# A change to a kernel

A Trainium2 kernel in raw Bass. Each change is traced through the code before it is run; then its result is given, and at the end why.

## The inputs

From the reference program:

~~~python
kernel_name = 'mk_audio_tower_d1_tok_audfeat256_r4_e3303e'
~~~

The reference program's inputs, by name, type and shape:

~~~text
x: float32 [32, 1, 10240]
L0_tok_conv0_w: float32 [128, 1, 10]
L0_tok_conv0_b: float32 [128]
L0_tok_conv1_w: float32 [128, 128, 8]
L0_tok_conv1_b: float32 [128]
L0_tok_conv2_w: float32 [128, 128, 4]
L0_tok_conv2_b: float32 [128]
L0_tok_conv3_w: float32 [128, 128, 4]
L0_tok_conv3_b: float32 [128]
L0_tok_n0_w: float32 [128]
L0_tok_n0_b: float32 [128]
L0_tok_n1_w: float32 [128]
L0_tok_n1_b: float32 [128]
L0_tok_n2_w: float32 [128]
L0_tok_n2_b: float32 [128]
L0_tok_n3_w: float32 [128]
L0_tok_n3_b: float32 [128]
L0_tok_n4_w: float32 [128]
L0_tok_n4_b: float32 [128]
L0_tok_mlp_w1: float32 [128, 512]
L0_tok_mlp_b1: float32 [512]
L0_tok_mlp_w2: float32 [512, 512]
L0_tok_mlp_b2: float32 [512]
L0_tok_mlp_w3: float32 [512, 1]
L0_tok_mlp_b3: float32 [1]
L0_attn_W_qkv: float32 [64, 192]
L0_attn_b_qkv: float32 [192]
L0_attn_W_out: float32 [64, 64]
L0_attn_b_out: float32 [64]
L0_ffn_route_id: int32 [64]
L0_ffn_Wi: float32 [128, 64]
L0_ffn_bi: float32 [128]
L0_ffn_Wr: float32 [2, 16, 128, 128]
L0_ffn_br: float32 [2, 16, 128]
L0_ffn_Ws: float32 [2, 1, 128, 128]
L0_ffn_bs: float32 [2, 1, 128]
L0_ffn_Wo: float32 [64, 128]
L0_ffn_bo: float32 [64]
~~~

## The kernel

This version passes the check below. Parts that the changes do not touch are left out, as marked.

~~~python
from contextlib import ExitStack
import numpy as np
import concourse.bass as bass
from concourse import mybir
F32 = mybir.dt.float32
F32R = mybir.dt.float32r
I32 = mybir.dt.int32
ALU = mybir.AluOpType
ACT = mybir.ActivationFunctionType
AX = mybir.AxisListType.X
B, L = 32, 10240
C = 128
GB = 4
NG = B // GB
T0, T1, T2, T3 = 2048, 512, 256, 128
PH = 8
NW = T0 // PH
TAPS0, STRIDE0, PAD0 = 10, 5, 3
KX = TAPS0 * PH
KQ = KX + PH
HP = PH // 2
K0 = KQ + 1
N = 2 * NW
W1P = T1 // 2 + 2
W2P = T2 + 2
DM = 512
MC = DM // C
TN = T3 // 2
D = 64
TOPK = T3 // 2
RG = 2
NR = GB * RG
TOK = 64
E = 16
EPS, TEMP = 1e-5, 1e-5
NEG = -3.0e38
IDENT, TRI, SHIFT, MEANS, ONES = 0, 128, 256, 384, 512
RAMP = 640
PHASE = RAMP + TN + 1
SAME = PHASE + PH
HALF = SAME + KQ
ROWNO = HALF + 32
HIGHW = ROWNO + 1
LOWW = HIGHW + HP
LOWROW = LOWW + HP
NCONST = LOWROW + 1
CEN = TAPS0 + 4
GAIN, OFFS = CEN, CEN + 5
MB1, MB2, MW3 = CEN + 10, CEN + 14, CEN + 18
BS, BI, B3 = CEN + 22, CEN + 24, CEN + 25
NVEC = CEN + 26
def at(group, per, k):
    i, off = group
    c = off * per + k
    return c if i is None else i * per + c
def build(nc, a):
    with ExitStack() as ctx:
        def sb(name, shape, dt=F32):
            return ctx.enter_context(nc.sbuf_tensor(name, shape, dt))
        def ps(name):
            return ctx.enter_context(nc.psum_tensor(name, [128, 512], F32))
        def sem(name):
            return ctx.enter_context(nc.semaphore(name))
# ... lines 64 to 103 left out
        KINDS = (1, 2, 3, 4)
        WIDE = {1: 512, 2: 512, 3: 512, 4: GB * TN}
# ... lines 106 to 156 left out
        pF, pC = ps("pF"), [ps(f"pC{n}") for n in range(3)]
# ... lines 158 to 170 left out
        s_xg, s_xs, s_xr, s_xp = sem("x_halves_loaded"), sem("x_scaled"), sem("x_rounded"), sem("x_parts")
        s_c0, s_h0h, s_h0l, s_pad0 = sem("conv0"), sem("h0_high"), sem("h0_low"), sem("h0_pads")
        s_c1, s_c2, s_c3 = sem("conv1"), sem("conv2"), sem("conv3")
        s_conv = {1: s_c1, 2: s_c2, 3: s_c3}
        s_pad1, s_pad2 = sem("h1_pads"), sem("h2_pads")
        ns = {n: {x: sem(f"n{n}_{x}") for x in ("y", "sq", "var", "eps", "rstd", "rb", "z", "act", "hi", "lo")}
              for n in KINDS}
        PER = {1: 4, 2: 2, 3: 1, 4: 1}
        s_ft, s_fsum, s_fmean, s_ftc = sem("fT"), sem("f_sum"), sem("f_mean"), sem("fT_centred")
        s_m1, s_g1, s_g1h, s_g1l = sem("mlp1"), sem("gelu1"), sem("gelu1_high"), sem("gelu1_low")
        s_m2, s_g2, s_g2sum, s_m3, s_exp3, s_sig = sem("mlp2"), sem("gelu2"), sem("gelu2_summed"), sem("mlp3"), sem("exp3"), sem("sigmoid")
        s_tot, s_impn, s_cum, s_over, s_wm = sem("total"), sem("imp_normed"), sem("cumsum"), sem("over"), sem("wmat_product")
        s_wmat, s_pool, s_hb = sem("wmat"), sem("pooled"), sem("h_plus_bout")
        s_ln, s_lr, s_lx, s_lxp, s_lxt = ({n: sem(f"ln{n}_{x}") for n in (1, 2)}
                                          for x in ("stats", "rstd", "x", "xT_product", "xT"))
        s_qkvp, s_q, s_v, s_sp, s_s = (sem(x) for x in ("qkv_product", "queries", "v", "score_product", "scores"))
        s_top, s_sm, s_e, s_etp, s_et = (sem(x) for x in ("topk", "masked", "exp", "expT_product", "expT"))
        s_op, s_ha = sem("attn_product"), sem("attn_added")
        s_hc = sem("ha_plus_bo")
        s_fp, s_u, s_res, s_out, s_wr = (sem(x) for x in ("ffn_product", "ffn_relu", "result", "stored", "experts_loaded"))
        s_chain = {x: sem(f"chain_{x}") for x in ("sigmoid", "total", "over", "ln1", "ln2", "mask", "den")}
        SMALL = [(wqkvt[:, :, :], a["wqkvt"]), (wout[:, :], a["wout"]), (bout[:, :], a["bout"]),
                 (wi[:, :], a["wi"]), (ws[:, :, :], a["ws"]), (brt[:, :, :], a["brt"]), (wo[:, :], a["wo"]),
# ... lines 194 to 201 left out
        PRE, FIRST = (None, 0), (None, 1)
        LOOPS = NG - 3
        def nxt(group):
            return group[0], group[1] + 1
# ... lines 206 to 209 left out
            def pair(group, k, src):
                i, off = group
                return src[off * 2 + k:off * 2 + k + 1] if i is None else src[bass.ds(i * 2 + (off * 2 + k), 1)]
# ... lines 213 to 280 left out
        def _(pe):
            def mm(out, lhs, rhs, start=True, stop=True):
                return nc.tensor.matmul(out, lhs, rhs, start=start, stop=stop)
# ... lines 284 to 289 left out
            def fold_attention():
                pe.wait_ge(s_small, 16 * len(SMALL))
                mm(pT[0][0:D + 1, 0:D + 1], wqkvt[:, 0, :], wqkvt[:, 1, :])
                mm(pT[1][0:D + 1, 0:D], wqkvt[:, 2, :], wout[:, :]).then_inc(s_setup, 1)
            def quad_form(group, k):
                pe.wait_ge(s_x[k], at(group, 16, 16))
                if not (group is PRE and k == 0):
                    pe.wait_ge(s_xs, at(group, 4, 2 * k))
                mm(pF[0:KQ, :], gram[:, :], xt[k][:, :]).then_inc(s_quad, 1)
            def var0(group, k):
                pe.wait_ge(s_quadx, at(group, 2, k + 1))
                for b in range(4):
                    m = mm(pF[:, PH * b:PH * b + PH], xt[k][:, 128 * b:128 * b + 128],
                           cst[0:KQ, PHASE:PHASE + PH])
                m.then_inc(s_var0, 1)
# ... lines 305 to 312 left out
            def split3(out, wh, wl, xhi, xlo, first=True, last=True):
                mm(out, wh, xhi, first, False)
                mm(out, wh, xlo, False, False)
                return mm(out, wl, xhi, False, last)
            def conv0(group, k, js, before):
                for j in js:
                    if j in (0, HP):
                        pe.wait_ge(s_xp, at(group, 4, 2 * k + j // HP + 1))
                    if j >= 3:
                        pe.wait_ge(s_h0l, at(group, 2 * PH, PH * k + j - 2))
                    elif before and before[j]:
                        n, value = before[j]
                        pe.wait_ge(ns[n]["z"], value)
                    mm(pC[j % 3][:, :], w0h[:, j % HP, :], xp[:, j // HP, :], True, False)
                    mm(pC[j % 3][:, :], w0l[:, j % HP, :], xp[:, j // HP, :], False, True).then_inc(s_c0, 1)
            def conv1(group, k, r, taps):
                if group is PRE and k == r == 0 and taps[0] == 0:
                    pe.wait_ge(s_wcl, 1)
                if r == 0 and taps[0] == 0:
                    pe.wait_ge(s_h0l, at(group, 2 * PH, PH * k + PH))
                    pe.wait_ge(s_pad0, at(group, 2, k + 1))
                for t in taps:
                    p = 4 * r - 2 + t
                    o = 1 + p // PH
                    m = split3(pC[r][:, :], wch[:, t, :], wcl[:, t, :], h0[:, 0, p % PH, :, o:o + NW],
                               h0[:, 1, p % PH, :, o:o + NW], t == 0, t == 7)
                if taps[-1] == 7:
                    m.then_inc(s_c1, 1)
            def conv2(group, k, front):
                if group is PRE and k == 0:
                    pe.wait_ge(s_wcl, 2)
                pe.wait_ge(ns[1]["lo"], at(group, 4, 2 * k + 2))
                pe.wait_ge(s_pad1, at(group, 2, k + 1))
                if front:
                    pe.wait_ge(s_h0l, at(front[0], 2 * PH, PH * front[1] + 6))
                for t in range(4):
                    r, o = (t + 1) % 2, (0 if t == 0 else 2 if t == 3 else 1)
                    m = split3(pC[2][:, :], wch[:, 8 + t, :], wcl[:, 8 + t, :], h1[:, 0, r, :, o:o + T2],
                               h1[:, 1, r, :, o:o + T2], t == 0, t == 3)
                m.then_inc(s_c2, 1)
            def var(n, group, idx, buf=0, blocks=4, bank=None):
                bank = bank or var_bank[n][buf]
                pe.wait_ge(ns[n]["sq"], at(group, PER[n], idx))
                for b in range(blocks):
                    m = mm(bank[:, b:b + 1], sq[n][buf][:, 128 * b:128 * b + 128], cst[:, ONES:ONES + 1])
                m.then_inc(ns[n]["var"], 1)
            def spread(n, group, idx, bank, blocks=4):
                pe.wait_ge(ns[n]["rstd"], at(group, PER[n], idx))
                for b in range(blocks):
                    m = mm(bank[:, 128 * b:128 * b + 128], rstd[n][:, b:b + 1].to_broadcast([128, 128]), ident)
                m.then_inc(ns[n]["rb"], 1)
            def conv3(group, gc, bank=pM[0]):
                pe.wait_ge(ns[2]["lo"], at(group, 2, 2))
                pe.wait_ge(s_pad2, at(group, 2, 2))
                if gc:
                    pe.wait_ge(ns[4]["z"], at(gc, 1, 1))
                for t in range(4):
                    m = split3(bank[:, :], wch[:, 12 + t, :], wcl[:, 12 + t, :], h2[:, 0, :, t:t + 2 * T3 - 1:2],
                               h2[:, 1, :, t:t + 2 * T3 - 1:2], t == 0, t == 3)
                m.then_inc(s_c3, 1)
            def f_transposes(group, gc=None):
                pe.wait_ge(ns[3]["act"], at(group, 1, 1))
                if gc:
                    pe.wait_ge(ns[4]["z"], at(gc, 1, 1))
                for b in range(GB):
                    m = nc.tensor.transpose(pM[1][:, 128 * b:128 * b + 128], f[:, 128 * b:128 * b + 128], ident)
                m.then_inc(s_ft, 1)
# ... lines 380 to 401 left out
            def mlp3(group):
                pe.wait_ge(s_g2sum, at(group, MC, MC))
                for b in range(GB):
                    m = mm(pM[0][:, b:b + 1], g2sum[:, 128 * b:128 * b + 128], cst[:, ONES:ONES + 1])
                m.then_inc(s_m3, 1)
            def total(group):
                pe.wait_ge(s_sig, at(group, 1, 1))
                mm(pM[1][:, 0:GB], cst[:, ONES:ONES + 128], imp[:, :]).then_inc(s_tot, 1)
            def cumsum(group):
                pe.wait_ge(s_impn, at(group, 1, 1))
                mm(pM[1][:, 0:GB], cst[:, TRI:TRI + 128], impn[:, :]).then_inc(s_cum, 1)
            def shares(group):
                pe.wait_ge(s_over, at(group, 1, 1))
                mm(pM[0][:, 0:GB * TN], cst[:, SHIFT:SHIFT + 128], diff[:, :, :]).then_inc(s_wm, 1)
# ... lines 416 to 420 left out
            def x_transposes(group, banks=pT):
                wait_apart(pe, s_lx[1], at(group, 1, 1))
                for b in range(GB):
                    m = nc.tensor.transpose(banks[0][0:D, 128 * b:128 * b + 128], lx[:, b, :], ident)
                m.then_inc(s_lxp[1], 1)
            def qkv(group, gd, banks=pT):
                pe.wait_ge(s_lxt[1], at(group, 1, 1))
                if gd:
                    pe.wait_ge(s_res, at(gd, 1, 1))
                mm(banks[1][0:D + 1, :], wqk[:, :], lxt[:, :]).then_inc(s_qkvp, 1)
                for b in range(GB):
                    m = mm(banks[0][:, D * b:D * b + D], lxt[:, 128 * b:128 * b + 128], wvo[:, :])
                m.then_inc(s_qkvp, 1)
            def scores(group, banks=pT):
                pe.wait_ge(s_q, at(group, 1, 1))
                for b in range(GB):
                    w = slice(128 * b, 128 * b + 128)
                    m = mm(banks[1][:, w], qT[:, w], lxt[:, w])
                m.then_inc(s_sp, 1)
            def e_transposes(group):
                pe.wait_ge(s_e, at(group, 1, 1))
                for b in range(GB):
                    m = nc.tensor.transpose(pT[0][:, 128 * b:128 * b + 128], e[:, b, :], ident)
                m.then_inc(s_etp, 1)
            def attend(group):
                pe.wait_ge(s_et, at(group, 1, 1))
                for b in range(GB):
                    m = mm(pT[0][:, D * b:D * b + D], eT[:, b, :], v[:, b, :])
                m.then_inc(s_op, 1)
            def x2_transposes(group):
                wait_apart(pe, s_lx[2], at(group, 1, 1))
                for b in range(GB):
                    m = nc.tensor.transpose(pT[1][0:D, 128 * b:128 * b + 128], l2x[:, b, :], ident)
                m.then_inc(s_lxp[2], 1)
            def ffn_in(group):
                pe.wait_ge(s_lxt[2], at(group, 1, 1))
                mm(pT[0][:, :], wi[:, :], l2t[:, :]).then_inc(s_fp, 1)
            def ffn_layer(group, l):
                i, off = group
                if l == 0:
                    pe.wait_ge(s_wr, at(group, 16 * NR, 16 * NR))
                wait_apart(pe, s_u, at(group, 3, l + 1))
                p = pT[1 - l]
                hot = onehot[:, off * NR:off * NR + NR] if i is None else onehot[:, bass.ds(i * NR + off * NR, NR)]
                hot = hot.unsqueeze(2).to_broadcast([E, NR, TOK])
                mm(p[:, :], brl[:, l, :], hot, True, False)
                for n in range(NR):
                    w = slice(TOK * n, TOK * n + TOK)
                    nc.tensor.matmul(p[:, w], wr[:, n, l, :], u[l][:, w], start=False, stop=False,
                                     skip_group_check=True)
                mm(p[:, :], brh[:, l, :], hot, False, True).then_inc(s_fp, 1)
            def ffn_out(group):
                pe.wait_ge(s_u, at(group, 3, 3))
                for b in range(GB):
                    m = mm(pT[1][:, D * b:D * b + D], u[2][:, 128 * b:128 * b + 128], wo[:, :])
                m.then_inc(s_fp, 1)
            def middle_last(gb, gc, gd):
                conv2(gb, 1, None)
                mlp3(gc)
                e_transposes(gd)
                total(gc)
                var(2, gb, 2)
                attend(gd)
                cumsum(gc)
                spread(2, gb, 2, pC[2])
                shares(gc)
                pool(gc)
                conv3(gb, None, late3)
                x2_transposes(gd)
                var(4, gc, 1, blocks=2)
                ffn_in(gd)
                var(3, gb, 1, bank=late3)
                spread(4, gc, 1, pM[0], 2)
                spread(3, gb, 1, late3)
                ffn_layer(gd, 0)
                f_transposes(gb, gc)
                mlp1(gb, (0, 1))
                ffn_layer(gd, 1)
                mlp1(gb, (2, 3))
                ffn_out(gd)
                x_transposes(gc)
                qkv(gc, gd)
                mlp2(gb, (0,))
                scores(gc)
                mlp2(gb, (1, 2, 3))
            def tail_last(gc, gd):
                mlp3(gc)
                total(gc)
                cumsum(gc)
                shares(gc)
                pool(gc)
                var(4, gc, 1, blocks=2)
                spread(4, gc, 1, pM[0], 2)
                e_transposes(gd)
                x_transposes(gc, lateT)
                attend(gd)
                qkv(gc, None, lateT)
                scores(gc, lateT)
                x2_transposes(gd)
                ffn_in(gd)
                ffn_layer(gd, 0)
                ffn_layer(gd, 1)
                ffn_out(gd)
            def body(gf, gb, gc, gd):
                ng = gf and nxt(gf)
                before = gb and ((1, at(gb, 4, 3)), (1, at(gb, 4, 4)), (2, at(gb, 2, 1)))
                if gf: conv0(gf, 0, (0,), before)
                if gf: conv0(gf, 0, (1, 2), before)
                if gf: quad_form(gf, 1)
                if gf is PRE: fold_attention()
                if gc: mlp3(gc)
                if gf: conv0(gf, 0, (3, 4, 5), None)
                if gc: total(gc)
                if gd: e_transposes(gd)
                if gf: conv0(gf, 0, (6, 7), None)
                if gf: var0(gf, 1)
                if gc: cumsum(gc)
                if gd: attend(gd)
                if gb: conv2(gb, 1, gf and (gf, 0))
                if gc: shares(gc)
                if gf: conv1(gf, 0, 0, range(0, 4))
                if gb: var(2, gb, 2)
                if gf: conv1(gf, 0, 0, range(4, 8))
                if gd: x2_transposes(gd)
                if gc: pool(gc)
                if gf: spread0(gf, 1, 0)
                if gb: spread(2, gb, 2, pC[2])
                if gc: var(4, gc, 1, blocks=2)
                if gf: conv1(gf, 0, 1, range(0, 4))
                if gf: spread0(gf, 1, 1)
                if gd: ffn_in(gd)
                if gf: var(1, gf, 1, 0)
                if gf: conv1(gf, 0, 1, range(4, 8))
                if gc: spread(4, gc, 1, pM[0], 2)
                if gf: spread(1, gf, 1, pC[0])
                if gd: ffn_layer(gd, 0)
                if gb: conv3(gb, gc)
                if gf: var(1, gf, 2, 1)
                if gd: ffn_layer(gd, 1)
                if gf: spread(1, gf, 2, pC[1])
                if gb: var(3, gb, 1)
                if gd: ffn_out(gd)
                before = gf and ((1, at(gf, 4, 1)), (1, at(gf, 4, 2)), gb and (2, at(gb, 2, 2)))
                if gf: conv0(gf, 1, (0, 1, 2), before)
                if gf: quad_form(ng, 0)
                if gc: x_transposes(gc)
                if gf: conv0(gf, 1, (3,), None)
                if gb: spread(3, gb, 1, pM[0])
                if gf: conv0(gf, 1, (4, 5), None)
                if gc: qkv(gc, gd)
                if gb: f_transposes(gb)
                if gf: conv0(gf, 1, (6, 7), None)
                if gc: scores(gc)
                if gf: var0(ng, 0)
                if gf: conv2(gf, 0, (gf, 1))
                if gb: mlp1(gb, (0, 1))
                if gf: conv1(gf, 1, 0, range(0, 4))
                if gb: mlp1(gb, (2, 3))
                if gf: conv1(gf, 1, 0, range(4, 8))
                if gf: var(2, gf, 1)
                if gf: spread0(ng, 0, 0)
                if gb: mlp2(gb, (0,))
                if gf: conv1(gf, 1, 1, range(0, 4))
                if gf: spread0(ng, 0, 1)
                if gf: spread(2, gf, 1, pC[2])
                if gf: var(1, gf, 3, 0)
                if gb: mlp2(gb, (1,))
                if gf: conv1(gf, 1, 1, range(4, 8))
                if gb: mlp2(gb, (2,))
                if gf: spread(1, gf, 3, pC[0])
                if gf: var(1, gf, 4, 1)
                if gb: mlp2(gb, (3,))
                if gf: spread(1, gf, 4, pC[1])
            pe.wait_ge(s_dset, 6)
            quad_form(PRE, 0)
            var0(PRE, 0)
            spread0(PRE, 0, 0)
            spread0(PRE, 0, 1)
            pe.wait_ge(s_dset, 9)
            pe.wait_ge(s_w0l, 1)
            body(PRE, None, None, None)
            pe.wait_ge(s_rest, 3)
            body(FIRST, PRE, None, None)
            body((None, 2), FIRST, PRE, None)
            with pe.Fori(0, LOOPS) as i:
                body((i, 3), (i, 2), (i, 1), (i, 0))
            middle_last((None, NG - 1), (None, NG - 2), (None, NG - 3))
            tail_last((None, NG - 1), (None, NG - 2))
            body(None, None, None, (None, NG - 1))
        @block.scalar
        def _(sc):
            def do(out, in_, func, **k):
                return nc.scalar.activation(out, in_, func, **k)
            def relu0(group, k, js):
                for j in js:
                    sc.wait_ge(s_c0, at(group, 2 * PH, PH * k + j + 1))
                    do(h0[:, 0, j, :, 1:1 + NW], pC[j % 3][:, :].rearrange("p (b w) -> p b w", b=2), ACT.Relu)\
                        .then_inc(s_h0h, 1)
            def squares(n, group, idx, src, buf=0, cols=512):
                sc.wait_ge(s_pool if n == 4 else s_conv[n], at(group, PER[n], idx))
                nb = len(y[n])
                if n < 3 and not (group[0] is None and group[1] * PER[n] + idx <= nb):
                    sc.wait_ge(ns[n]["lo"], at(group, PER[n], idx - nb))
                bias = {} if n == 4 else {"bias": cen[:, TAPS0 + n:TAPS0 + n + 1]}
                do(y[n][buf][:, 0:cols], src, ACT.Identity, **bias).then_inc(ns[n]["y"], 1)
                do(sq[n][buf][:, 0:cols], src, ACT.Square, **bias).then_inc(ns[n]["sq"], 1)
            def relu(n, group, idx, cols=512):
                sc.wait_ge(ns[n]["z"], at(group, PER[n], idx))
                x = y[n][(idx - 1) % len(y[n])][:, 0:cols]
                do(x, x, ACT.Relu, bias=vec[:, OFFS + n:OFFS + n + 1],
                   scale=vec[:, GAIN + n:GAIN + n + 1]).then_inc(ns[n]["act"], 1)
            def gelu1(group, ms):
                for m in ms:
                    sc.wait_ge(s_m1, at(group, MC, m + 1))
                    if m >= 2:
                        sc.wait_ge(s_g1l, at(group, MC, m - 1))
                    do(g1[m % 2][:, :], pM[m % 2][:, :], ACT.Gelu, bias=vec[:, MB1 + m:MB1 + m + 1]).then_inc(s_g1, 1)
            def gelu2(group, ms):
                for m in ms:
                    sc.wait_ge(s_m2, at(group, MC, m + 1))
                    do(g2[:, m, :], pM[m % 2][:, :], ACT.Gelu, bias=vec[:, MB2 + m:MB2 + m + 1]).then_inc(s_g2, 1)
            def exp3(group):
                sc.wait_ge(s_m3, at(group, 1, 1))
                do(sig[:, 0, :], pM[0][:, 0:GB], ACT.Exp, bias=neg3[:, :], scale=-1.0).then_inc(s_exp3, 1)
            def x_rows(group, second, banks=pT):
                sc.wait_ge(s_lxp[1 + second], at(group, 1, 1))
                do((l2t if second else lxt)[0:D, :], banks[second][0:D, :], ACT.Copy).then_inc(s_lxt[1 + second], 1)
            def q_rows(group, banks=pT):
                sc.wait_ge(s_qkvp, at(group, 2, 1))
                do(qT[:, :], banks[1][0:D + 1, :], ACT.Copy).then_inc(s_q, 1)
            def v_rows(group, banks=pT):
                sc.wait_ge(s_qkvp, at(group, 2, 2))
                do(v[:, :, :], banks[0][:, 0:GB * D].rearrange("p (b d) -> p b d", b=GB), ACT.Copy).then_inc(s_v, 1)
            def copy_scores(group, banks=pT):
                sc.wait_ge(s_sp, at(group, 1, 1))
                do(s[:, :, :], banks[1][:, :].rearrange("p (b d) -> p b d", b=GB), ACT.Copy, scale=float(D) ** -0.5)\
                    .then_inc(s_s, 1)
            def exps(group):
                sc.wait_ge(s_sm, at(group, 1, 1))
                for b in range(GB):
                    x = do(e[:, b, :], s[:, b, :], ACT.Exp, bias=nmax[:, b:b + 1], accum_out=den[:, b:b + 1])
                x.then_inc(s_e, 1)
            def e_rows(group):
                sc.wait_ge(s_etp, at(group, 1, 1))
                do(eT[:, :, :], pT[0][:, :].rearrange("p (b d) -> p b d", b=GB), ACT.Copy).then_inc(s_et, 1)
            def ffn_relu(group, l):
                sc.wait_ge(s_fp, at(group, 4, l + 1))
                b = vec[:, BI:BI + 1] if l == 0 else vec[:, BS + l - 1:BS + l]
                do(u[l][:, :], pT[l % 2][:, :], ACT.Relu, bias=b).then_inc(s_u, 1)
            def middle_last(gb, gc, gd):
                exps(gd)
                relu(1, gb, 4)
                squares(2, gb, 2, pC[2][:, :])
                exp3(gc)
                e_rows(gd)
                relu(2, gb, 2)
                squares(4, gc, 1, pM[1][:, 0:GB * TN], cols=GB * TN)
                x_rows(gd, 1)
                squares(3, gb, 1, late3[:, :])
                ffn_relu(gd, 0)
                relu(4, gc, 1, GB * TN)
                relu(3, gb, 1)
                ffn_relu(gd, 1)
                gelu1(gb, (0, 1))
                ffn_relu(gd, 2)
                gelu1(gb, (2, 3))
                x_rows(gc, 0)
                q_rows(gc)
                v_rows(gc)
                gelu2(gb, (0,))
                copy_scores(gc)
                gelu2(gb, (1, 2, 3))
            def tail_last(gc, gd):
                exp3(gc)
                squares(4, gc, 1, pM[1][:, 0:GB * TN], cols=GB * TN)
                exps(gd)
                relu(4, gc, 1, GB * TN)
                e_rows(gd)
                x_rows(gc, 0, lateT)
                q_rows(gc, lateT)
                v_rows(gc, lateT)
                copy_scores(gc, lateT)
                x_rows(gd, 1)
                for l in range(3):
                    ffn_relu(gd, l)
            def body(gf, gb, gc, gd):
                ng = gf and nxt(gf)
                if gd: exps(gd)
                if gf: relu0(gf, 0, (0, 1, 2))
                if gb: relu(1, gb, 4)
                if gc: exp3(gc)
                if gf: relu0(gf, 0, (3, 4, 5))
                if gd: e_rows(gd)
                if gf: relu0(gf, 0, (6, 7))
                if gb: squares(2, gb, 2, pC[2][:, :])
                if gd: x_rows(gd, 1)
                if gf: squares(1, gf, 1, pC[0][:, :], 0)
                if gc: squares(4, gc, 1, pM[1][:, 0:GB * TN], cols=GB * TN)
                if gb: relu(2, gb, 2)
                if gd: ffn_relu(gd, 0)
                if gc: relu(4, gc, 1, GB * TN)
                if gf: squares(1, gf, 2, pC[1][:, :], 1)
                if gf: relu(1, gf, 1)
                if gd: ffn_relu(gd, 1)
                if gb: squares(3, gb, 1, pM[0][:, :])
                if gd: ffn_relu(gd, 2)
                if gf: relu(1, gf, 2)
                if gf: relu0(gf, 1, (0, 1, 2))
                if gc: x_rows(gc, 0)
                if gb: relu(3, gb, 1)
                if gf: relu0(gf, 1, (3, 4, 5))
                if gc: q_rows(gc)
                if gc: v_rows(gc)
                if gf: relu0(gf, 1, (6, 7))
                if gc: copy_scores(gc)
                if gf: squares(2, gf, 1, pC[2][:, :])
                if gb: gelu1(gb, range(MC))
                if gf: squares(1, gf, 3, pC[0][:, :], 0)
                if gb: gelu2(gb, (0,))
                if gf: relu(2, gf, 1)
                if gb: gelu2(gb, (1,))
                if gf: squares(1, gf, 4, pC[1][:, :], 1)
                if gf: relu(1, gf, 3)
                if gb: gelu2(gb, (2, 3))
            def conv_high(n):
                sc.wait_ge(s_wcc, n + 1)
                t = slice(CT1 * n, CT1 * n + CT1)
                do(wch[:, t, :], wc_raw[:, t, :], ACT.Copy).then_inc(s_wch, 1)
            sc.wait_ge(s_const, 32)
            conv_high(0)
            conv_high(1)
            body(PRE, None, None, None)
            body(FIRST, PRE, None, None)
            body((None, 2), FIRST, PRE, None)
            with sc.Fori(0, LOOPS) as i:
                body((i, 3), (i, 2), (i, 1), (i, 0))
            middle_last((None, NG - 1), (None, NG - 2), (None, NG - 3))
            tail_last((None, NG - 1), (None, NG - 2))
            body(None, None, None, (None, NG - 1))
        @block.vector
        def _(ve):
            V = nc.vector
            count = [0]
            def step(ins):
                count[0] += 1
                ins.then_inc(s_dset, 1)
                ve.wait_ge(s_dset, count[0])
            def split(hi, lo, x):
                step(V.tensor_copy(hi, x))
                step(V.tensor_tensor(lo, x, hi.bitcast(F32), ALU.subtract))
            ve.wait_ge(s_const, 32)
            step(V.tensor_copy(w0gain[:, KQ:K0], vec[:, OFFS:OFFS + 1]))
            ve.wait_ge(s_setup, 1)
            step(V.tensor_tensor(cen[:, :], vec[:, 0:CEN], pM[0][:, 0:CEN], ALU.subtract))
            step(V.tensor_copy(w0rep[:, :].rearrange("p (t j) -> p t j", j=PH),
                               cen[:, 0:TAPS0 + 1].unsqueeze(2).to_broadcast([128, TAPS0 + 1, PH])))
            for d in range(2):
                step(V.tensor_scalar(w0gain[:, KQ // 2 * d:KQ // 2 * (d + 1)].rearrange("p (t j) -> p t j", j=HP),
                                     cen[:, 0:TAPS0 + 1].unsqueeze(2).to_broadcast([128, TAPS0 + 1, HP]),
                                     vec[:, GAIN:GAIN + 1], None, ALU.mult))
            ve.wait_ge(s_setup, 2)
            step(V.tensor_tensor(gram[:, :], pF[0:KQ, 0:KQ], cst[0:KQ, SAME:SAME + KQ], ALU.mult))
            ve.wait_ge(s_setup, 3)
            split(w0th[:, :], w0tl[:, :], pC[0][0:K0, 0:128])
            step(V.tensor_tensor(w0h[:, :, :], w0th[:, :].bitcast(F32).unsqueeze(1).to_broadcast([K0, HP, 128]),
                                 cst[0:K0, HIGHW:HIGHW + HP].unsqueeze(2).to_broadcast([K0, HP, 128]), ALU.mult))
            def conv_means(n):
                ve.wait_ge(s_wcload, 16)
                t = slice(CT1 * n, CT1 * n + CT1)
                step(V.tensor_reduce(wc_mean[:, t], wc_raw[:, t, :], AX, ALU.add))
                step(V.tensor_scalar(wc_mean[:, t], wc_mean[:, t], 1.0 / C, None, ALU.mult))
            def conv_centre(n):
                t = slice(CT1 * n, CT1 * n + CT1)
                V.tensor_tensor(wc_raw[:, t, :], wc_raw[:, t, :],
                                wc_mean[:, t].unsqueeze(2).to_broadcast([128, CT1, 128]), ALU.subtract)\
                    .then_inc(s_wcc, 1)
            def later_small():
                step(V.tensor_scalar(neg3[:, :], vec[:, B3:B3 + 1], -1.0, None, ALU.mult))
                ve.wait_ge(s_setup, 4)
                step(V.tensor_copy(wqk[:, :], pT[0][0:D + 1, 0:D + 1]))
                step(V.tensor_copy(wvo[:, :], pT[1][0:D + 1, 0:D]))
                step(V.tensor_copy(route_f[:, :], route_i[:, :]))
                step(V.tensor_scalar(onehot[:, :], route_f[:, :], cst[0:E, ROWNO:ROWNO + 1], None, ALU.is_equal))
                step(V.tensor_scalar(route_in[:, :], route_f[0:1, :], 0.0, None, ALU.is_ge))
                step(V.tensor_scalar(route_c[:, :], route_f[0:1, :], float(E), None, ALU.is_lt))
                step(V.tensor_tensor(route_in[:, :], route_in[:, :], route_c[:, :], ALU.mult))
                step(V.tensor_scalar(route_c[:, :], route_f[0:1, :], 0.0, float(E), ALU.max, ALU.min))
                step(V.tensor_scalar(route_c[:, :], route_c[:, :], -float(E), None, ALU.add))
                step(V.tensor_tensor(route_c[:, :], route_c[:, :], route_in[:, :], ALU.mult))
                step(V.tensor_scalar(pick[:, :], route_c[:, :], float(E), None, ALU.add))
                for l in range(2):
                    step(V.tensor_tensor(ws[:, l, :], ws[:, l, :], ident, ALU.add))
                split(brh[:, :, :], brl[:, :, :], brt[:, :, :])
                V.memset(lv[:, :], 1.0).then_inc(s_rest, 1)
            def later_mlp():
                ve.wait_ge(s_mlpw, 32)
                for hi, lo, raw in ((m1h[:, :], m1l[:, :], m1raw[:, :]), (m2h[:, :, :], m2l[:, :, :], m2raw[:, :, :])):
                    step(V.tensor_copy(hi, raw))
                    V.tensor_tensor(lo, raw, hi.bitcast(F32), ALU.subtract).then_inc(s_rest, 1)
# ... lines 820 to 824 left out
            def quad_x(group, k):
                ve.wait_ge(s_quad, at(group, 2, k + 1))
                V.tensor_tensor(xt[k][:, :], pF[0:KQ, :], xt[k][:, :], ALU.mult).then_inc(s_quadx, 1)
            def eps_0(group, k):
                ve.wait_ge(s_var0, at(group, 2, k + 1))
                V.tensor_scalar(eps0[:, :], pF[:, 0:32], 1.0 / (C - 1), EPS, ALU.mult, ALU.add)\
                    .then_inc(s_eps0, 1)
                root0(group, k)
            STEPS = 10
# ... lines 834 to 848 left out
            def spread_0(group, k):
                for half in range(2):
                    x = V.tensor_copy(rst0w[:, half, :, :].rearrange("p b (t j) -> p b t j", j=HP),
                                      rstd0[:, :].rearrange("p (b j) -> p b j", j=PH)[:, :, HP * half:HP * half + HP]
                                      .unsqueeze(2).to_broadcast([128, 4, KQ // HP, HP]))
                x.then_inc(s_rst0w, 1)
            def scale_x(group, k, half):
                n = at(group, 4, 2 * k + half + 1)
                if half == 0:
                    ve.wait_ge(s_xg, at(group, 32, 16 * k + 16))
                ve.wait_ge(s_rb0, n)
                x = xg[:, half, :]
                V.tensor_tensor(x, x, pF[0:KQ, :], ALU.mult).then_inc(s_xs, 1)
                ve.wait_ge(s_xs, n)
                V.tensor_copy(xround[:, :], x).then_inc(s_xr, 1)
                ve.wait_ge(s_xr, n)
                V.scalar_tensor_tensor(out=xp[0:KQ, half, :], in0=xround[:, :].bitcast(F32),
                                       scalar=cst[0:KQ, LOWROW:LOWROW + 1], in1=x, op0=ALU.mult, op1=ALU.add)\
                    .then_inc(s_xp, 1)
            def low0(group, k, js):
                for j in js:
                    ve.wait_ge(s_h0h, at(group, 2 * PH, PH * k + j + 1))
                    V.scalar_tensor_tensor(out=h0[:, 1, j, :, 1:1 + NW],
                                           in0=pC[j % 3][:, :].rearrange("p (b w) -> p b w", b=2), scalar=0.0,
                                           in1=h0[:, 0, j, :, 1:1 + NW].bitcast(F32), op0=ALU.max,
                                           op1=ALU.subtract).then_inc(s_h0l, 1)
            def eps(n, group, idx, buf=0, blocks=4, bank=None):
                bank = bank or var_bank[n][buf]
                ve.wait_ge(ns[n]["var"], at(group, PER[n], idx))
                V.tensor_scalar(vare[n][:, 0:blocks], bank[:, 0:blocks], 1.0 / (C - 1), EPS, ALU.mult, ALU.add)\
                    .then_inc(ns[n]["eps"], 1)
            def norm(n, group, idx, bank, buf=0, cols=512):
                ve.wait_ge(ns[n]["rb"], at(group, PER[n], idx))
                V.tensor_tensor(y[n][buf][:, 0:cols], y[n][buf][:, 0:cols], bank[:, 0:cols], ALU.mult)\
                    .then_inc(ns[n]["z"], 1)
            def centre_f(group):
                ve.wait_ge(s_ft, at(group, 1, 1))
                p = pM[1][:, :].rearrange("p (b c) -> p b c", b=GB)
                V.tensor_reduce(fsum[:, :], p, AX, ALU.add).then_inc(s_fsum, 1)
                ve.wait_ge(s_fsum, at(group, 1, 1))
                V.tensor_scalar(fmean[:, :], fsum[:, :], 1.0 / C, None, ALU.mult).then_inc(s_fmean, 1)
                ve.wait_ge(s_fmean, at(group, 1, 1))
                V.tensor_tensor(ftc[:, :, :], p, fmean[:, :].unsqueeze(2).to_broadcast([128, GB, 128]),
                                ALU.subtract).then_inc(s_ftc, 1)
# ... lines 893 to 897 left out
            def sum_g2(group, ms):
                for m in ms:
                    ve.wait_ge(s_g2, at(group, MC, m + 1))
                    w = vec[:, MW3 + m:MW3 + m + 1]
                    if m == 0:
                        V.tensor_scalar(g2sum[:, :], g2[:, m, :], w, None, ALU.mult).then_inc(s_g2sum, 1)
                    else:
                        ve.wait_ge(s_g2sum, at(group, MC, m))
                        V.scalar_tensor_tensor(out=g2sum[:, :], in0=g2[:, m, :], scalar=w, in1=g2sum[:, :],
                                               op0=ALU.mult, op1=ALU.add).then_inc(s_g2sum, 1)
# ... lines 908 to 915 left out
            def sigmoid(group):
                ve.wait_ge(s_exp3, at(group, 1, 1))
                link = chain(s_chain["sigmoid"], 2)
                link(group, V.tensor_scalar(sig[:, 1, :], sig[:, 0, :], 1.0, None, ALU.add))
                link(group, V.reciprocal(sig[:, 2, :], sig[:, 1, :]))
                V.tensor_scalar(imp[:, :], sig[:, 2, :], TEMP, None, ALU.add).then_inc(s_sig, 1)
            def normalise(group):
                ve.wait_ge(s_tot, at(group, 1, 1))
                link = chain(s_chain["total"], 1)
                link(group, V.reciprocal(rtot[:, :], pM[1][:, 0:GB]))
                V.scalar_tensor_tensor(out=impn[:, :], in0=imp[:, :], scalar=float(TN), in1=rtot[:, :],
                                       op0=ALU.mult, op1=ALU.mult).then_inc(s_impn, 1)
            def overs(group):
                ve.wait_ge(s_cum, at(group, 1, 1))
                link = chain(s_chain["over"], 1 + GB)
                link(group, V.tensor_copy(cums[:, :], pM[1][:, 0:GB]))
                for b in range(GB):
                    link(group, V.tensor_scalar(over[:, b, :], cst[:, RAMP:RAMP + TN + 1], cums[:, b:b + 1], 0.0,
                                                ALU.add, ALU.max), b == GB - 1)
                V.tensor_tensor(diff[:, :, :], over[:, :, 0:TN], over[:, :, 1:TN + 1], ALU.subtract)\
                    .then_inc(s_over, 1)
            def copy_shares(group):
                ve.wait_ge(s_wm, at(group, 1, 1))
                V.tensor_copy(wmat[:, :, :], pM[0][:, 0:GB * TN].rearrange("p (b n) -> p b n", b=GB))\
                    .then_inc(s_wmat, 1)
# ... lines 941 to 948 left out
            def ln_apply(group, src, dst, which):
                ve.wait_ge(s_lr[which], at(group, 1, 1))
                for b in range(GB):
                    x = V.tensor_scalar(dst[:, b, :], src[:, b, :], mv[:, b, 0:1], lr[:, b:b + 1],
                                        ALU.subtract, ALU.mult)
                x.then_inc(s_lx[which], 1)
            h_rows = h[:, 0:GB * D].rearrange("p (b n) -> p b n", b=GB)
            def ln1_stats(group):
                ve.wait_ge(ns[4]["act"], at(group, 1, 1))
                ln_stats(group, h_rows, 1)
            def ln2_stats(group):
                ve.wait_ge(s_ha, at(group, 1, 1))
                ln_stats(group, ha[:, :, :], 2)
            NTOP = TOPK // 8
            def topk(group, rounds):
                for r in rounds:
                    if r == 0:
                        wait_apart(ve, s_s, at(group, 1, 1))
                    src = s if r == 0 else swork
                    for b in range(GB):
                        if r:
                            wait_apart(ve, s_top, at(group, TOPS, (2 * r - 1) * GB + b + 1))
                        V.max(top[:, b, :], src[:, b, :]).then_inc(s_top, 1)
                    if r < NTOP - 1:
                        for b in range(GB):
                            wait_apart(ve, s_top, at(group, TOPS, 2 * r * GB + b + 1))
                            V.match_replace(swork[:, b, :], top[:, b, :], src[:, b, :], NEG).then_inc(s_top, 1)
            TOPS = (2 * NTOP - 1) * GB
            def mask(group):
                ve.wait_ge(s_top, at(group, TOPS, TOPS))
                link = chain(s_chain["mask"], GB + 1)
                for b in range(GB):
                    link(group, V.scalar_tensor_tensor(out=s[:, b, :], in0=s[:, b, :], scalar=top[:, b, 7:8],
                                                       in1=s[:, b, :], op0=ALU.is_ge, op1=ALU.mult), b == GB - 1)
                link(group, V.tensor_reduce(smax[:, :], s[:, :, :], AX, ALU.max))
                V.tensor_scalar(nmax[:, :], smax[:, :], -1.0, None, ALU.mult).then_inc(s_sm, 1)
            def add_attn(group):
                ve.wait_ge(s_e, at(group, 1, 1))
                link = chain(s_chain["den"], 1)
                link(group, V.reciprocal(rden[:, :], den[:, :]), False)
                ve.wait_ge(s_hb, at(group, 1, 1))
                ve.wait_ge(s_op, at(group, 1, 1))
                ve.wait_ge(s_chain["den"], at(group, 1, 1))
                for b in range(GB):
                    x = V.scalar_tensor_tensor(out=ha[:, b, :], in0=pT[0][:, D * b:D * b + D], scalar=rden[:, b:b + 1],
                                               in1=hb[:, b, :], op0=ALU.mult, op1=ALU.add)
                x.then_inc(s_ha, 1)
            def result(group):
                ve.wait_ge(s_hc, at(group, 1, 1))
                ve.wait_ge(s_fp, at(group, 4, 4))
                V.tensor_tensor(res[:, :, :], pT[1][:, 0:GB * D].rearrange("p (b d) -> p b d", b=GB), hc[:, :, :],
                                ALU.add).then_inc(s_res, 1)
            def middle_last(gb, gc, gd):
                sigmoid(gc)
                normalise(gc)
                eps(2, gb, 2)
                overs(gc)
                norm(2, gb, 2, pC[2])
                copy_shares(gc)
                add_attn(gd)
                ln2_stats(gd)
                ln_apply(gd, ha, l2x, 2)
                eps(4, gc, 1, blocks=2)
                eps(3, gb, 1, bank=late3)
                norm(4, gc, 1, pM[0], cols=GB * TN)
                norm(3, gb, 1, late3)
                ln1_stats(gc)
                centre_f(gb)
                ln_apply(gc, h_rows, lx, 1)
                low1(gb, range(MC))
                result(gd)
                sum_g2(gb, (0,))
                topk(gc, range(0, 2))
                sum_g2(gb, (1,))
                topk(gc, range(2, 3))
                sum_g2(gb, (2,))
                topk(gc, range(3, 4))
                sum_g2(gb, (3,))
            def tail_last(gc, gd):
                topk(gd, range(4, 5))
                sigmoid(gc)
                topk(gd, range(5, 6))
                normalise(gc)
                overs(gc)
                topk(gd, range(6, 7))
                copy_shares(gc)
                topk(gd, range(7, 8))
                mask(gd)
                eps(4, gc, 1, blocks=2)
                norm(4, gc, 1, pM[0], cols=GB * TN)
                ln1_stats(gc)
                ln_apply(gc, h_rows, lx, 1)
                add_attn(gd)
                ln2_stats(gd)
                ln_apply(gd, ha, l2x, 2)
                topk(gc, range(0, 8))
                mask(gc)
                result(gd)
            def body(gf, gb, gc, gd):
                ng = gf and nxt(gf)
                if gf: low0(gf, 0, (0, 1, 2))
                if gf: quad_x(gf, 1)
                if gc: sigmoid(gc)
                if gf: low0(gf, 0, (3, 4, 5))
                if gc: normalise(gc)
                if gf: low0(gf, 0, (6, 7))
                if gc: overs(gc)
                if gd: add_attn(gd)
                if gd: ln2_stats(gd)
                if gf: eps_0(gf, 1)
                if gd: ln_apply(gd, ha, l2x, 2)
                if gc: copy_shares(gc)
                if gf: spread_0(gf, 1)
                if gb: eps(2, gb, 2)
                if gf is PRE: later_small()
                if gf is FIRST: add_shared(0)
                if gf: scale_x(gf, 1, 0)
                if gb: norm(2, gb, 2, pC[2])
                if gc: eps(4, gc, 1, blocks=2)
                if gf: eps(1, gf, 1, 0)
                if gc: norm(4, gc, 1, pM[0], cols=GB * TN)
                if gf: scale_x(gf, 1, 1)
                if gf: norm(1, gf, 1, pC[0], 0)
                if gc: ln1_stats(gc)
                if gc: ln_apply(gc, h_rows, lx, 1)
                if gf: eps(1, gf, 2, 1)
                if gf: norm(1, gf, 2, pC[1], 1)
                if gb: eps(3, gb, 1)
                if gd: result(gd)
                if gf: low0(gf, 1, (0, 1, 2))
                if gf: quad_x(ng, 0)
                if gb: norm(3, gb, 1, pM[0])
                if gf: low0(gf, 1, (3, 4, 5))
                if gb: centre_f(gb)
                if gf: low0(gf, 1, (6, 7))
                if gf: eps_0(ng, 0)
                if gf: spread_0(ng, 0)
                if gf is PRE: later_mlp()
                if gf is FIRST: add_shared(1)
                if gc: topk(gc, range(0, 2))
                if gb: low1(gb, range(MC))
                if gc: topk(gc, range(2, 4))
                if gf: eps(2, gf, 1)
                if gf: scale_x(ng, 0, 0)
                if gb: sum_g2(gb, (0,))
                if gc: topk(gc, range(4, 5))
                if gf: norm(2, gf, 1, pC[2])
                if gf: scale_x(ng, 0, 1)
                if gb: sum_g2(gb, (1,))
                if gf: eps(1, gf, 3, 0)
                if gc: topk(gc, range(5, 7))
                if gf: norm(1, gf, 3, pC[0], 0)
                if gf: eps(1, gf, 4, 1)
                if gc: topk(gc, range(7, 8))
                if gc: mask(gc)
                if gb: sum_g2(gb, (2,))
                if gf: norm(1, gf, 4, pC[1], 1)
                if gb: sum_g2(gb, (3,))
            quad_x(PRE, 0)
            conv_means(0)
            eps_0(PRE, 0)
            spread_0(PRE, 0)
            conv_centre(0)
            ve.wait_ge(s_ready, 1)
            scale_x(PRE, 0, 0)
            scale_x(PRE, 0, 1)
            conv_means(1)
            conv_centre(1)
            body(PRE, None, None, None)
            body(FIRST, PRE, None, None)
            body((None, 2), FIRST, PRE, None)
            with ve.Fori(0, LOOPS) as i:
                body((i, 3), (i, 2), (i, 1), (i, 0))
            middle_last((None, NG - 1), (None, NG - 2), (None, NG - 3))
            tail_last((None, NG - 1), (None, NG - 2))
            body(None, None, None, (None, NG - 1))
        @block.gpsimd
        def _(po):
            G = nc.gpsimd
            def root(out, in_):
                return G.tensor_tensor(out, in_, cst[:, HALF:HALF + in_.shape[1]], ALU.pow)
            def keep(out, in_):
                return G.tensor_scalar(out, in_, 1.0, 0.0, ALU.mult, ALU.add)
            def rootn(n, group, idx, blocks=4):
                po.wait_ge(ns[n]["eps"], at(group, PER[n], idx))
                root(rstd[n][:, 0:blocks], vare[n][:, 0:blocks]).then_inc(ns[n]["rstd"], 1)
            def pads0(group, k):
                wait_apart(po, s_h0l, at(group, 2 * PH, PH * k + PH))
                for dj, dw, sj, sw in ((6, 0, 2, 1), (7, 0, 1, 1), (0, NW + 1, 6, NW), (1, NW + 1, 5, NW)):
                    x = keep(h0[:, :, dj, :, dw:dw + 1], h0[:, :, sj, :, sw:sw + 1].bitcast(F32))
                x.then_inc(s_pad0, 1)
            def splitn(n, group, idx, hi, lo, src):
                wait_apart(po, ns[n]["act"], at(group, PER[n], idx))
                keep(hi, src).then_inc(ns[n]["hi"], 1)
                po.wait_ge(ns[n]["hi"], at(group, PER[n], idx))
                G.tensor_tensor(lo, src, hi.bitcast(F32), ALU.subtract).then_inc(ns[n]["lo"], 1)
            def split1(group, k, r):
                splitn(1, group, 2 * k + r + 1, h1[:, 0, r, :, 1:1 + T2], h1[:, 1, r, :, 1:1 + T2],
                       y[1][r][:, :].rearrange("p (b w) -> p b w", b=2))
            def pads1(group, k):
                wait_apart(po, ns[1]["lo"], at(group, 4, 2 * k + 2))
                for dr, dw, sr, sw in ((1, 0, 1, 1), (0, T2 + 1, 0, T2)):
                    x = keep(h1[:, :, dr, :, dw:dw + 1], h1[:, :, sr, :, sw:sw + 1].bitcast(F32))
                x.then_inc(s_pad1, 1)
            def split2(group, k):
                b = slice(2 * k, 2 * k + 2)
                splitn(2, group, k + 1, h2[:, 0, b, 1:1 + T2], h2[:, 1, b, 1:1 + T2],
                       y[2][0][:, :].rearrange("p (b w) -> p b w", b=2))
                wait_apart(po, ns[2]["lo"], at(group, 2, k + 1))
                for dw, sw in ((0, 2), (T2 + 1, T2 - 1)):
                    x = keep(h2[:, :, b, dw:dw + 1], h2[:, :, b, sw:sw + 1].bitcast(F32))
                x.then_inc(s_pad2, 1)
            def split3(group):
                splitn(3, group, 1, fh[:, :], fl[:, :], f[:, :])
            def high1(group, ms):
                for m in ms:
                    wait_apart(po, s_g1, at(group, MC, m + 1))
                    keep(g1h[:, m, :], g1[m % 2][:, :]).then_inc(s_g1h, 1)
            def add_bout(group, gd):
                po.wait_ge(ns[4]["act"], at(group, 1, 1))
                if gd:
                    po.wait_ge(s_ha, at(gd, 1, 1))
                G.tensor_tensor(hb[:, :, :], h[:, 0:GB * D].rearrange("p (b n) -> p b n", b=GB),
                                bout[:, :].unsqueeze(1).to_broadcast([128, GB, D]), ALU.add).then_inc(s_hb, 1)
            def add_bo(group):
                po.wait_ge(s_ha, at(group, 1, 1))
                G.tensor_tensor(hc[:, :, :], ha[:, :, :], bo[:, :].unsqueeze(1).to_broadcast([128, GB, D]),
                                ALU.add).then_inc(s_hc, 1)
            def ln_root(group, which):
                po.wait_ge(s_ln[which], at(group, 1, 1))
                root(lr[:, :], lv[:, :]).then_inc(s_lr[which], 1)
            def middle_last(gb, gc, gd):
                rootn(2, gb, 2)
                split2(gb, 1)
                ln_root(gd, 2)
                rootn(4, gc, 1, 2)
                rootn(3, gb, 1)
                add_bo(gd)
                split3(gb)
                ln_root(gc, 1)
                add_bout(gc, gd)
                high1(gb, range(MC))
# ... lines 1191 to 1267 left out
def kernel(**inputs):
# ... lines 1269 to 1307 left out
    a = {k: nc.dram_tensor(f"in_{k}", v.shape, mybir.dt.from_np(v.dtype), kind="ExternalInput").ap()
         for k, v in arrays.items()}
    a["sums"] = nc.dram_tensor("sums", (E + 1, 128, 2, 128), F32).ap()
    a["out"] = nc.dram_tensor("out", (B, C, TN), F32, kind="ExternalOutput").ap()
# ... lines 1312 to 1315 left out
~~~

## The check

Each version is built for the chip and then run in the instruction-level simulator with its race detector on. The run must end, and the outputs must be finite and agree with the reference within bounds. A version can fail by a data race, a semaphore race, a deadlock, NaN or inf, wrong values, a read of memory that it has not written, or a refusal by the build. The simulator fills memory that was never written with NaN and refuses most reads of bytes that still belong to an earlier tile.

## Change 1, to the kernel above

~~~diff
--- before.py
+++ after.py
@@ -530,15 +530,15 @@
                 if gf is PRE: fold_attention()
                 if gc: mlp3(gc)
                 if gf: conv0(gf, 0, (3, 4, 5), None)
-                if gc: total(gc)
                 if gd: e_transposes(gd)
                 if gf: conv0(gf, 0, (6, 7), None)
+                if gc: total(gc)
                 if gf: var0(gf, 1)
-                if gc: cumsum(gc)
                 if gd: attend(gd)
                 if gb: conv2(gb, 1, gf and (gf, 0))
+                if gc: cumsum(gc)
+                if gf: conv1(gf, 0, 0, range(0, 4))
                 if gc: shares(gc)
-                if gf: conv1(gf, 0, 0, range(0, 4))
                 if gb: var(2, gb, 2)
                 if gf: conv1(gf, 0, 0, range(4, 8))
                 if gd: x2_transposes(gd)
@@ -557,19 +557,19 @@
                 if gb: conv3(gb, gc)
                 if gf: var(1, gf, 2, 1)
                 if gd: ffn_layer(gd, 1)
+                if gb: var(3, gb, 1)
                 if gf: spread(1, gf, 2, pC[1])
-                if gb: var(3, gb, 1)
                 if gd: ffn_out(gd)
                 before = gf and ((1, at(gf, 4, 1)), (1, at(gf, 4, 2)), gb and (2, at(gb, 2, 2)))
                 if gf: conv0(gf, 1, (0, 1, 2), before)
                 if gf: quad_form(ng, 0)
                 if gc: x_transposes(gc)
-                if gf: conv0(gf, 1, (3,), None)
+                if gf: conv0(gf, 1, (3, 4), None)
                 if gb: spread(3, gb, 1, pM[0])
-                if gf: conv0(gf, 1, (4, 5), None)
+                if gf: conv0(gf, 1, (5,), None)
                 if gc: qkv(gc, gd)
+                if gf: conv0(gf, 1, (6, 7), None)
                 if gb: f_transposes(gb)
-                if gf: conv0(gf, 1, (6, 7), None)
                 if gc: scores(gc)
                 if gf: var0(ng, 0)
                 if gf: conv2(gf, 0, (gf, 1))
@@ -727,8 +727,9 @@
                 if gf: relu(1, gf, 2)
                 if gf: relu0(gf, 1, (0, 1, 2))
                 if gc: x_rows(gc, 0)
+                if gf: relu0(gf, 1, (3, 4))
                 if gb: relu(3, gb, 1)
-                if gf: relu0(gf, 1, (3, 4, 5))
+                if gf: relu0(gf, 1, (5,))
                 if gc: q_rows(gc)
                 if gc: v_rows(gc)
                 if gf: relu0(gf, 1, (6, 7))
@@ -1049,13 +1050,12 @@
                 if gf: low0(gf, 0, (0, 1, 2))
                 if gf: quad_x(gf, 1)
                 if gc: sigmoid(gc)
-                if gf: low0(gf, 0, (3, 4, 5))
+                if gf: low0(gf, 0, range(3, 8))
                 if gc: normalise(gc)
-                if gf: low0(gf, 0, (6, 7))
-                if gc: overs(gc)
                 if gd: add_attn(gd)
                 if gd: ln2_stats(gd)
                 if gf: eps_0(gf, 1)
+                if gc: overs(gc)
                 if gd: ln_apply(gd, ha, l2x, 2)
                 if gc: copy_shares(gc)
                 if gf: spread_0(gf, 1)
@@ -1077,10 +1077,10 @@
                 if gd: result(gd)
                 if gf: low0(gf, 1, (0, 1, 2))
                 if gf: quad_x(ng, 0)
+                if gf: low0(gf, 1, (3,))
                 if gb: norm(3, gb, 1, pM[0])
-                if gf: low0(gf, 1, (3, 4, 5))
+                if gf: low0(gf, 1, range(4, 8))
                 if gb: centre_f(gb)
-                if gf: low0(gf, 1, (6, 7))
                 if gf: eps_0(ng, 0)
                 if gf: spread_0(ng, 0)
                 if gf is PRE: later_mlp()
@@ -1094,15 +1094,16 @@
                 if gc: topk(gc, range(4, 5))
                 if gf: norm(2, gf, 1, pC[2])
                 if gf: scale_x(ng, 0, 1)
+                if gc: topk(gc, range(5, 6))
                 if gb: sum_g2(gb, (1,))
                 if gf: eps(1, gf, 3, 0)
-                if gc: topk(gc, range(5, 7))
+                if gc: topk(gc, range(6, 7))
                 if gf: norm(1, gf, 3, pC[0], 0)
                 if gf: eps(1, gf, 4, 1)
                 if gc: topk(gc, range(7, 8))
                 if gc: mask(gc)
+                if gf: norm(1, gf, 4, pC[1], 1)
                 if gb: sum_g2(gb, (2,))
-                if gf: norm(1, gf, 4, pC[1], 1)
                 if gb: sum_g2(gb, (3,))
             quad_x(PRE, 0)
             conv_means(0)
~~~

### Trace

1. Hunks in diff order.
- PE, first half: `total(gc)` (pM[1], waits s_sig) goes below `conv0(gf, 0, (6, 7))`. `cumsum(gc)` (pM[1], s_impn) goes below `conv2(gb, 1, ...)`. `shares(gc)` (pM[0], s_over) goes below the first half of conv1.
- PE: `var(3, gb, 1)` goes above `spread(1, gf, 2, pC[1])`.
- PE: conv0 of k=1 is regrouped (3,4), (5,), (6,7) around `spread(3, ..., pM[0])` and qkv. `f_transposes` (pM[1]) goes below (6,7).
- ACT: `relu0(gf, 1, (3, 4))` goes above `relu(3, gb, 1)`, with (5,) after it.
- DVE: low0 3..7 goes above `normalise`; `overs` goes below `eps_0(gf, 1)`.
- DVE: `low0(gf, 1, (3,))` goes above `norm(3)`; low0 4..7 goes above `centre_f`.
- DVE: topk round 5 goes above `sum_g2(1)`; `norm(1, gf, 4)` goes above `sum_g2(2)`.
No buffer, semaphore, count or shape is new.

2. First-half order, deadlock question, k=0, counts relative to the group. PE conv0 j=6 waits s_h0l 4 (low0 j=3), and j=7 waits 5. DVE runs low0 0..2, quad_x, sigmoid, then low0 3..7. quad_x waits s_quad from `quad_form(gf, 1)`, above both. sigmoid waits s_exp3; ACT reaches `exp3` after relu0 0..2 and `relu(1, gb, 4)`, and PE `mlp3` stands before conv0 (3,4,5). low0 6 needs relu0 6 on ACT, which follows `e_rows(gd)`, whose s_etp comes from `e_transposes`, placed before conv0 (6,7). Nothing there needs total, so the chain runs through.

3. Next, total waits s_sig, already issued by DVE before low0 3..7. `normalise` waits s_tot and sets s_impn. PE goes on to var0 (s_quadx from quad_x) and attend (s_et from e_rows). DVE add_attn waits s_op, met by attend; s_hb is from gpsimd. Then come ln2_stats and eps_0, which waits s_var0, met by var0 above attend. None of these waits on cumsum.

4. Could cumsum below conv2 close a cycle? conv2(gb, 1) waits `ns[1]["lo"]` 4, s_pad1 and s_h0l 6. The lo value comes from `split1` after `relu(1, gb, 4)`, which waits z 4 from the previous body's DVE tail. s_h0l 6 is low0 j=5, before normalise. So conv2 needs nothing from overs or later on DVE. cumsum then satisfies s_cum, and overs runs.

5. shares below `conv1(..., range(0, 4))`: conv1 waits s_h0l 8 and s_pad0. DVE reaches low0 7 long before overs. pads0 is gpsimd work; its body order is left out. Could gpsimd sit before pads0 on something only DVE after copy_shares supplies? The printed DVE operations after copy_shares with gpsimd consumers start with `eps(2, gb, 2)`, which needs `var(2, gb, 2)`; PE placed that var after conv1's first half in both orders, so such a gpsimd order would already have been stuck. ln_root(gd, 2) needs s_ln[2] from ln2_stats, which now precedes overs. No new edge closes a cycle.

6. Banks of these three. total writes pM[1]: the old content was read by gelu2, and s_sig follows exp3, mlp3 and the full s_g2sum, so all gelu2 reads are done. cumsum overwrites what `V.reciprocal(rtot[:, :], pM[1][:, 0:GB])` read; s_impn comes after that link. pool is left out, but it needs wmat, which follows overs' copy of pM[1]. shares writes pM[0]; exp3 read that bank before s_sig, hence before s_over. conv1 writes pC[0] after s_h0l 8, so low0 j=6 has finished with it. conv2 writes pC[2] after s_h0l 6, which is low0 j=5, the last user of that bank.

7. Is var(2) now issued directly after shares a collision with copy_shares on pM[0]? `var_bank` is not among the printed lines. The paired calls spread and norm for n=2 use pC[2]; the deciding definition is not shown, and var(2) followed shares and could overlap copy_shares before as well. conv1 only lay between as delay, never as an ordering with DVE. No verdict rests on it.

8. overs below eps_0 on DVE: overs writes cums, over and diff; eps_0 writes eps0 and calls root0, left out. The over chain has its own `s_chain["over"]`, five counts per group. diff's old reader is the previous group's shares, which s_wm ordered through copy_shares. `ln_apply(gd, ...)` still follows ln2_stats and its s_lr wait, so mv and lr are not overwritten: ln1_stats remains later.

9. `var(3, gb, 1)` above spread(1, gf, 2): it waits ns[3] sq. ACT reaches `squares(3)` after relu(1, gf, 1) and ffn_relu(gd, 1), and before relu(1, gf, 2). relu(1, gf, 1) needs norm(1, gf, 1), which needs spread(1, gf, 1), earlier on PE. ffn_relu(gd, 1) needs s_fp 2 from ffn_layer 0, earlier. squares(3) needs conv3, earlier. Hence spread(1, gf, 2) is not required by var(3). DVE waits at norm(1, gf, 2) until that spread, then runs eps(3); order matches.

10. Second half, k=1, base PH=8. PE conv0 3 waits s_h0l 9, conv0 4 waits 10 plus s_xp 4 from scale_x(gf, 1, 1). ACT relu0 3,4 needs exactly these, and they stand before spread(3). DVE low0 3 follows relu0 3; then norm(3) waits rb from spread(3), whose rstd needs eps(3), earlier on DVE. PE reaches spread(3) needing only low0 0 and 1. ACT relu(3) waits that norm. All consistent.

11. Then conv0 5 waits 11 (low0 2). qkv waits x_rows and result, both earlier. conv0 6 waits 12: low0 3, issued before norm(3). conv0 7 waits 13: low0 4, needing relu0 4, which ACT did before relu(3). Had relu0 4 followed relu(3) this would still resolve. ACT then does relu0 5, q_rows, v_rows (qkv's two increments), relu0 6,7. DVE low0 5..7 follow. PE f_transposes waits relu(3), and centre_f follows low0 7 with s_ft. scores waits s_q, done. No cycle.

12. Banks there: conv0 3..7 use pC[0], pC[1], pC[2], pC[0], pC[1], each guarded by low0 j-3. spread(3) writes pM[0] after eps(3) read it (rstd chain). f_transposes writes pM[1] with its act wait unchanged; conv0 does not touch it. low0 reads pC while norm reads pM[0], in order on one engine.

13. topk split 5 / 6: round 5 waits `(2 * r - 1) * GB + b + 1` = 37..40, set by round 4's match_replace at counts 37..40. Round 6 waits 45..48, set by round 5. The same 60 increments occur in order. sum_g2 and eps(1, gf, 3) touch neither top nor swork.

14. norm(1, gf, 4) above sum_g2(2): it waits rb 4 from the last spread on PE, behind mlp2(gb, (3,)). mlp2 is left out; its bank pM[1] was read by gelu2 1, which ACT runs before squares(1, gf, 4). Even gelu2 2,3 follow relu(1, gf, 3), fed by norm(1, gf, 3), earlier on DVE. The printed DVE sum_g2(2) waits s_g2 only, and its writes (g2sum) feed mlp3 in the next body. So norm 4 never waits on sum_g2 2.

15. Ends of the pipeline: PRE drops gb, gc and gd lines, FIRST gc and gd lines, group 2 gd lines, and the order of the moved lines that remain is a subsequence of that traced. The loop runs 5 trips with identical order, so a middle trip adds nothing. `body(None, None, None, (None, NG - 1))` keeps only gd lines, whose mutual order is unchanged. The order from body group 7 into middle_last stays valid: that routine starts with relu(1, gb, 4) and conv2, fed by the norm just moved earlier.

16. Weighing: every moved wait has its producer earlier on an order that does not return to it. The riskiest move is shares and cumsum behind conv2 and conv1, closed by conv2's and conv1's waits resting on low0 0..7, now above normalise. Left-out gpsimd order and mlp2 leave a small remainder. A pass is forecast.

Verdict before the run: it passes the check (chance of passing: 92 in 100).

### Result

The version passed the check.

## Why change 1 passed

A near version deadlocked:

~~~text
DeadlockException: Deadlock detected!
simulate(): machine quiescent with 57 timeline(s) still parked — deadlock:
  core 0 I-1140: parked on SemWait { wait: SyncWait { sync_type: semaphore, id: 131, ant_name: Some("h0_low"), wait_mode: sem_ge_imm, wait_value: Some(28), wait_reg: None }, receive_overhead_ns: 29 }
  core 0 I-2775: parked on SemWait { wait: SyncWait { sync_type: semaphore, id: 164, ant_name: Some("n3_z"), wait_mode: sem_ge_imm, wait_value: Some(1), wait_reg: None }, receive_overhead_ns: 8 }
~~~

From that version to this one:

~~~diff
--- before.py
+++ after.py
@@ -728,6 +728,7 @@
                 if gf: relu0(gf, 1, (0, 1, 2))
                 if gc: x_rows(gc, 0)
+                if gf: relu0(gf, 1, (3, 4))
                 if gb: relu(3, gb, 1)
-                if gf: relu0(gf, 1, (3, 4, 5))
+                if gf: relu0(gf, 1, (5,))
                 if gc: q_rows(gc)
                 if gc: v_rows(gc)
~~~

The tightest place is a two-queue order around `relu(3, gb, 1)`. The change makes the Vector engine run `low0(gf, 1, (3,))` before `norm(3, gb, 1, pM[0])`. low0 for j=3 waits `s_h0h` at PH + 4 = 12 within the group, and the scalar engine's relu0 for j=3 supplies that. `relu(3, gb, 1)` on the scalar engine waits n3's z, which that norm increments. The line that keeps the order open is `if gf: relu0(gf, 1, (3, 4))` above `if gb: relu(3, gb, 1)`.

The near version kept `relu0(gf, 1, (3, 4, 5))` below the relu. The scalar engine then waits for norm(3), while the Vector engine waits in low0 for a relu0 queued behind that relu.

The message fits the first body with a gb. n3_z at 1 is `at(PRE, 1, 1)`, likely I-2775 in `relu(3, gb, 1)`. h0_low at 28 is 16 + 12 for group FIRST, k=1, j=6: likely I-1140, PE in conv0 waiting for low0 j=3. PE is past `spread(3, gb, 1, pM[0])` by then, so the missing event is low0 j=3. In the kernel before the change, low0 (3, 4, 5) stood below norm(3), so relu0 could stay below the relu. The rule comes from the code's in-order queues and its waits.

On a chip. No chip run of this version is shown, and a pass in the simulator leaves that open.

The trace in hindsight. The forecast was right. Step 10 decided it: relu0 3,4 before relu(3), low0 3 before norm(3), and spread(3) needing only counts 9 and 10. It did not spell out that the reverse scalar order deadlocks, and step 16 called shares and cumsum the riskiest move, while the near run shows the tight spot is relu0 against relu(3).

Step 15 is false in "that routine starts with relu(1, gb, 4)": on the scalar engine `exps(gd)` comes first, and the conclusion is unharmed. Step 14 is false in "waits s_g2 only": for m above 0, `sum_g2` also waits `s_g2sum`, which the Vector engine's own earlier `sum_g2` increments, so that conclusion stands too. The counts recompute, 37..40, 45..48, 60 and five trips among them.

Steps 5, 6, 7, 8 and 14 lean partly on left-out code (the Pool body order, pool, `var_bank`, root0, mlp2); the pass settles those doubts for the simulator.

To carry over. When a Vector step is moved ahead of an event that the scalar engine waits for, check that the scalar work feeding that step also stands before the scalar wait.
